# A change to a kernel

A Trainium2 kernel in Tile. Each change is traced through the code before it is run; then its result is given, and at the end why.

## The inputs

From the reference program:

~~~python
kernel_name = 'mk_flamingo_gated_d1_seqx_r2_0bf9e9'
~~~

The reference program's inputs, by name, type and shape:

~~~text
x: float32 [16, 256, 1024]
ctx_512: float32 [16, 256, 256]
g_xattn: float32 [1]
g_ffn: float32 [1]
L0_ffn_w_cls: float32 [64, 1024]
L0_ffn_bias: float32 [64]
L0_ffn_w_gate_up: float32 [32, 1024, 1024]
L0_ffn_w_down: float32 [32, 512, 1024]
~~~

## The kernel

This version passes the check below. Parts that the changes do not touch are left out, as marked.

~~~python
import math
from contextlib import ExitStack
import concourse.bacc as bacc
import concourse.bass as bass
import concourse.tile as tile
from concourse import bass_utils, mybir
from concourse._compat import with_exitstack
F16 = mybir.dt.float16
F32 = mybir.dt.float32
I32 = mybir.dt.int32
AF = mybir.ActivationFunctionType
ALU = mybir.AluOpType
AX = mybir.AxisListType
PSUM = bass.MemoryType.PSUM
DRAM = bass.MemoryType.DRAM
P = 128
B, S, H = 16, 256, 1024
CT = 256
QH, KV, D, G = 32, 8, 32, 4
T = B * S
NT = T // P
E, Z, TOPK = 32, 32, 8
NE = E + Z
I = 512
CAP = 512
NB = CAP // P
HC = H // P
IC = I // P
ROW = H + E
# ... lines 30 to 36 stand in the diff
    xf = x.rearrange("b s h -> (b s) h")
    cp = ctx.enter_context(tc.tile_pool(name="cp", bufs=1))
    dp = ctx.enter_context(tc.tile_pool(name="dp", bufs=1, space=DRAM))
    sp = ctx.enter_context(tc.tile_pool(name="shared", bufs=1))
    stg = [sp.tile([P, 4096], F32, name=f"stg{i}") for i in range(3)]
# ... lines 42 to 232 stand in the diff
                    for a, w in ((ph, 0), (ph, 1), (pl, 0)):
                        for k in range(2):
# ... lines 235 to 335 stand in the diff
            t = stg[q].rearrange("p (c a f) -> p c a f", c=HC, a=2)
            for a in range(2):
                nc.sync.dma_start(t[:, :, a, :], w_gu[e].rearrange("(c p) f -> p c f", p=P)[
                    :, :, a * I + q * 256 : a * I + q * 256 + 256])
        else:
            nc.sync.dma_start(stg[2].rearrange("p (c h) -> p c h", c=IC),
                              w_dn[e].rearrange("(c p) h -> p c h", p=P))
    def convert(e):
        for q in range(3):
            w = wd[e % 2] if q == 2 else wg[(1 + 2 * e + q) % 3]
            ex.setdefault(e, {}).setdefault("w", []).append(w)
            for k in range(4):
                src = stg[q][:, k * 1024 : k * 1024 + 1024]
                h = w[:, k * 1024 : k * 1024 + 1024]
                l = w[:, 4096 + k * 1024 : 5120 + k * 1024]
                nc.scalar.mul(h, src, WS)
                nc.vector.scalar_tensor_tensor(l, src, WS, h, op0=ALU.mult, op1=ALU.subtract)
# ... lines 353 to 376 stand in the diff
    rp = ctx.enter_context(tc.tile_pool(name="rpool", bufs=3))
    ap = ctx.enter_context(tc.tile_pool(name="apool", bufs=1))
    tp = ctx.enter_context(tc.tile_pool(name="tpool", bufs=2))
    ps_g = ctx.enter_context(tc.tile_pool(name="ps_g", bufs=2, space=PSUM))
    ps_y = ctx.enter_context(tc.tile_pool(name="ps_y", bufs=1, space=PSUM))
    ctx.enter_context(tc.manual_schedule())
    jt = cp.tile([P, NB, E], F32, name="jt")
    ridx = cp.tile([P, NB, E], I32, name="ridx")
    def locate(e0, e1):
        es = slice(e0, e1)
        for bk in range(NB):
            cmp = tp.tile([P, NT, e1 - e0], F16, tag="cg", name="cmp")
            nc.vector.tensor_scalar(cmp, incl[:, 1:, es], slot[:, bk : bk + 1], None, op0=ALU.is_le)
            nc.vector.reduce_sum(jt[:, bk, es], cmp.rearrange("p j e -> p e j"), axis=AX.X)
        nc.vector.tensor_scalar_min(jt[:, :, es], jt[:, :, es], float(NT - 1))
        nc.vector.tensor_add(ridx[:, :, es], jt[:, :, es], erow[:, es].unsqueeze(1).to_broadcast([P, NB, e1 - e0]))
    nbf = cp.tile([1, 2, E], F32, name="nbf")
    nbi = cp.tile([1, 2, E], I32, name="nbi")
    def sizes():
        for i, steps in enumerate((range(P, CAP, P), SIZES[:-1])):
            k = len(steps)
            lim = tp.tile([1, k], F32, tag="tk", name="lim")
            for n, v in enumerate(steps):
                nc.gpsimd.memset(lim[:, n : n + 1], float(v))
            gt = tp.tile([1, E, k], F32, tag="cg", name="gt")
            nc.vector.tensor_tensor(gt, incl[0:1, NT].unsqueeze(2).to_broadcast([1, E, k]),
                                    lim.unsqueeze(1).to_broadcast([1, E, k]), op=ALU.is_gt)
            nc.vector.reduce_sum(nbf[:, i], gt, axis=AX.X)
        nc.vector.tensor_copy(nbi, nbf)
    ET = mybir.EngineType
    ENGINES = (ET.PE, ET.Activation, ET.DVE, ET.Pool, ET.SP)
    FETCHERS = (ET.Pool, ET.SP)
    def reg(e, i, engines, n):
        return nc.values_load(nbi[0:1, i, e : e + 1], engines=engines, min_val=0, max_val=n - 1)
    def index(v, engines):
        return {k: v for k in engines}
    def seek(e):
        cg = tp.tile([P, NB, P], F32, tag="cg", name="cg")
        for bk in range(NB):
            nc.gpsimd.indirect_dma_start(
                out=cg[:, bk], out_offset=None, in_=cum,
                in_offset=bass.IndirectOffsetOnAxis(ap=ridx[:, bk, e : e + 1], axis=0),
                bounds_check=E * NT - 1, oob_is_err=False)
        ex.setdefault(e, {})["cg"] = cg
    def find(e):
        cg = ex[e]["cg"]
        nc.vector.tensor_tensor(cg, cg, slot.unsqueeze(2).to_broadcast([P, NB, P]), op=ALU.is_le)
        tk = tp.tile([P, NB], F32, tag="tk", name="tk")
        nc.vector.reduce_sum(tk, cg, axis=AX.X)
        nc.vector.scalar_tensor_tensor(tk, jt[:, :, e], float(P), tk, op0=ALU.mult, op1=ALU.add)
        pd = tp.tile([P, NB], F32, tag="pd", name="pd")
        nc.vector.tensor_scalar(pd, tk, float(T), slot[:, 0:1], op0=ALU.is_ge, op1=ALU.mult)
        ti = tp.tile([P, NB], I32, tag="ti", name="ti", bufs=4)
        nc.vector.tensor_add(ti, tk, pd)
        ex[e]["ti"] = ti
    def fetch(e):
        s = ex[e]
        xT = xb[e % 2].rearrange("p (c t) -> p c t", c=2 * HC)
        sw = tp.tile([P, NB], F32, tag="sw", name="sw", bufs=3)
        s.update(xT=xT, sw=sw)
        for arm in tc.Switch(index(reg(e, 0, FETCHERS, NB), FETCHERS), NB):
            gs = []
            for bk in range(arm + 1):
                g = rp.tile([P, ROW], F32, tag="g", name="g")
                nc.gpsimd.indirect_dma_start(
                    out=g, out_offset=None, in_=xg,
                    in_offset=bass.IndirectOffsetOnAxis(ap=s["ti"][:, bk : bk + 1], axis=0),
                    bounds_check=T + P - 1, oob_is_err=False)
                gh = g.bitcast(F16)
                for u in range(2):
                    nc.sync.dma_start_transpose(xT[:, u * HC : u * HC + HC, bk * P : bk * P + P],
                                                gh[:, u * H : u * H + H])
                gs.append(g)
                if bk >= 1:
                    nc.gpsimd.tensor_copy(sw[:, bk - 1 : bk], gs[bk - 1][:, H + e : H + e + 1])
            nc.gpsimd.tensor_copy(sw[:, arm : arm + 1], gs[arm][:, H + e : H + e + 1])
    def down(e, bk, M, y, cs=range(IC)):
        s = ex[e]
        dh = s["w"][2][:, :4096].rearrange("p (c h) -> p c h", c=IC)
        dl = s["w"][2][:, 4096:].rearrange("p (c h) -> p c h", c=IC)
        bs = slice(bk * P, bk * P + M)
        for c in cs:
            for i, (a, w) in enumerate(((ah, dh), (ah, dl), (al, dh))):
                for hf in range(2):
                    nc.tensor.matmul(y[:M, hf], a[:, c, bs], w[:, c, hf * 512 : hf * 512 + 512],
                                     start=c == 0 and i == 0, stop=c == IC - 1 and i == 2)
        if IC - 1 not in cs:
            return
        ys = tp.tile([P, H], F32, tag="ys", name="ys")
        nc.scalar.activation(ys[:M, :512], y[:M, 0], AF.Copy, scale=s["sw"][:M, bk : bk + 1])
        nc.vector.tensor_scalar_mul(ys[:M, 512:], y[:M, 1], s["sw"][:M, bk : bk + 1])
        nc.gpsimd.indirect_dma_start(
            out=out, out_offset=bass.IndirectOffsetOnAxis(ap=s["ti"][:M, bk : bk + 1], axis=0),
            in_=ys[:M], in_offset=None, compute_op=ALU.add)
    yt = [ps_y.tile([P, 2, 512], F32, name=f"y{i}") for i in range(2)]
    ah = ap.tile([P, IC, CAP], F16, name="ah")
    al = ap.tile([P, IC, CAP], F16, name="al")
    def expert(e, N, side):
        s = ex[e]
        xT = s["xT"]
        wh = [w[:, :4096].rearrange("p (c a f) -> p c a f", c=HC, a=2) for w in s["w"][:2]]
        wl = [w[:, 4096:].rearrange("p (c a f) -> p c a f", c=HC, a=2) for w in s["w"][:2]]
        pieces = TUNE["pc"][min(N // 64 - 1, 3) - 1]
        for j in range(IC):
            gu = []
            for a in range(2):
# ... lines 483 to 485 left out
                for c in range(HC):
                    for w, u in ((wh, 0), (wh, 1), (wl, 0)):
                        nc.tensor.matmul(g[:, :N], w[j // 2][:, c, a, fs], xT[:, u * HC + c, :N],
                                         start=m == 0, stop=m == 3 * HC - 1)
                        m += 1
                gu.append(g)
            for _ in range(pieces[j]):
                next(side, None)
            sl = tp.tile([P, CAP], F32, tag="sl", name="sl")
            nc.scalar.activation(sl[:, :N], gu[0][:, :N], AF.Silu, scale=1.0 / WS)
            nc.vector.scalar_tensor_tensor(sl[:, :N], gu[1][:, :N], 1.0 / WS, sl[:, :N], op0=ALU.mult, op1=ALU.mult)
            nc.vector.tensor_copy(ah[:, j, :N], sl[:, :N])
            split_lo(nc.vector, al[:, j, :N], sl[:, :N], ah[:, j, :N])
# ... lines 499 to 501 left out
        down(e, 0, P, yt[0], range(TUNE["c0"]))
# ... lines 503 to 511 left out
    locate(2, E)
# ... lines 513 to 516 left out
    for e in range(ne):
        if e + 1 < ne:
            ex[e + 1]["na"] = reg(e + 1, 1, ENGINES, len(SIZES))
        for arm in tc.Switch(index(ex[e]["na"], ENGINES), len(SIZES), hint=f"size{e}" if e and TUNE["hint"] else None):
            if e + 1 < ne:
                ex.setdefault(e + 1, {}).pop("w", None)
            side = convert(e + 1) if e + 1 < ne else iter(())
            expert(e, SIZES[arm], side)
        if e + 2 < ne and TUNE["fp"] == 0:
            fetch(e + 2)
        if e + 1 < ne and TUNE["hint"]:
            tc.switch_hint(index(ex[e + 1]["na"], ENGINES), len(SIZES), f"size{e + 1}")
        for i in range(TUNE["post"]):
            next(side, None)
        if e + 2 < ne and TUNE["fp"] == 1:
            fetch(e + 2)
        down(e, 0, P, yt[0], range(TUNE["c0"], IC))
        for _ in side:
# ... lines 535 to 540 left out
def kernel(x, ctx_512, g_xattn, g_ffn, L0_ffn_w_cls, L0_ffn_bias, L0_ffn_w_gate_up, L0_ffn_w_down, nb=B, moe=True, ne=E):
    arrays = {
        "x": x, "ctx_512": ctx_512, "g_xattn": g_xattn, "g_ffn": g_ffn, "w_cls": L0_ffn_w_cls,
        "bias": L0_ffn_bias, "w_gate_up": L0_ffn_w_gate_up, "w_down": L0_ffn_w_down,
# ... lines 545 to 547 left out
    out = nc.dram_tensor("out", (T + P, H), F32, kind="ExternalOutput").ap()
    with tile.TileContext(nc) as tc:
        block_kernel(tc, ap["x"], ap["ctx_512"], ap["g_xattn"], ap["g_ffn"], ap["w_cls"], ap["bias"],
                     ap["w_gate_up"], ap["w_down"], out, nb=nb, moe=moe, ne=ne)
    res = bass_utils.run_bass_kernel_spmd(nc, [arrays], core_ids=[0])
    return res.results[0]["out"][:T].reshape(B, S, H)
~~~

## The check

Each version is built for the chip and then run in the instruction-level simulator with its race detector on. The run must end, and the outputs must be finite and agree with the reference within bounds. A version can fail by a data race, a semaphore race, a deadlock, NaN or inf, wrong values, a read of memory that it has not written, or a refusal by the build. The simulator fills memory that was never written with NaN and refuses most reads of bytes that still belong to an earlier tile. Tile gives a tile its slot at its first write; tiles of one tag take their slots in the order in which the code first writes them, while other ready work may be reordered; a deadlock over slots is found when the kernel is built. The race detector takes semaphore waits and drains, with what follows from them, as order. Queue order serves between TensorE's matmuls and transposes, except in the row-tile case below; on another engine it does not order a compute instruction's write after an earlier compute instruction's read, whatever the distance. It also counts as data races, when nothing orders them, two engines on one PSUM bank and 32-partition quadrant, reads included; two matmuls from different row tiles of one tiling mode into one bank and quadrant; and two Pool instructions in which different Q7 cores both read or both write the same 16 partitions, the cores being counted from each operand's start partition. A wait on an engine's compute instruction covers its earlier compute instructions. Most reads of SBUF or PSUM bytes last written under another tensor's name are refused, padding included.

## Change 1, to the kernel above

~~~diff
--- before.py
+++ after.py
@@ -30,7 +30,12 @@
 WS = 64.0
 SIZES = (128, 160, 192, 256, 320, 384, 448, 512)
 EPS = 1e-5
-TUNE = dict(fp=0, hint=0, pc=((0, 3, 3, 2), (2, 2, 2, 2), (1, 3, 3, 1)), c0=2, post=4, hi=(), lo=(), r=(0, 0), q=(1, 1), x=0)
+TUNE = dict(man=0, fp=0, hint=1, pc=((0, 3, 3, 2), (2, 2, 2, 2), (1, 3, 3, 1)), c0=2, post=4, hi=(), lo=(), r=(0, 0), q=(1, 1),
+            lx=-16, lc=-16, lk=-12, ls=(-14, -13, -12, -11), ln=(-10, -6), lh=(-8, -2), ll=(-7, -1),
+            mn=(8, 0), mt=(10, 0), mp=(10, 4), F=16, sv=3, sw=4,
+            rs=(35, 36, 37, 39), rn=(40, 47), rh=(43, 49), rl=(44, 50), rg=(54, 54), rnv=(), lnv=(), lhv=(), rhv=(), dup=0,
+            rt=(55, 55, 56, 56, 57, 57, 57, 58), zw=-3, zz=-2,
+            cl=(8, 9, 48), cv=(30, 31, 32, 33, 34, 35, 36, 37, 60, 61, 62, 63))
 @with_exitstack
 def block_kernel(ctx, tc, x, ctxv, g_xattn, g_ffn, w_cls, bias, w_gu, w_dn, out, nb=B, moe=True, ne=E):
     nc = tc.nc
@@ -42,191 +47,229 @@
     wg = [sp.tile([P, 8192], F16, name=f"wg{i}") for i in range(3)]
     wd = [sp.tile([P, 8192], F16, name=f"wd{i}") for i in range(2)]
     xb = [sp.tile([P, 8192], F16, name=f"xb{i}") for i in range(2)]
-    actx = ExitStack()
-    atp = actx.enter_context(tc.tile_pool(name="atp", bufs=1))
     xg = dp.tile([T + P, ROW], F32, name="xg")
     cum = dp.tile([E * NT, P], F32, name="cum")
-    ones_h = atp.tile([P, P], F16, name="ones_h")
-    nc.gpsimd.memset(ones_h, 1.0)
-    tri = atp.tile([P, P], F16, name="tri")
-    nc.gpsimd.affine_select(tri, ones_h, pattern=[[1, P]], compare_op=ALU.is_ge,
-                            fill=0.0, base=0, channel_multiplier=-1)
-    ident = atp.tile([P, P], F16, name="ident")
-    nc.gpsimd.affine_select(ident, tri, pattern=[[-1, P]], compare_op=ALU.is_ge,
-                            fill=0.0, base=0, channel_multiplier=1)
-    bias_b = atp.tile([P, NE], F32, name="bias_b")
-    nc.sync.dma_start(bias_b, bias.rearrange("(o n) -> o n", o=1).to_broadcast([P, NE]))
     tg = cp.tile([P, 2], F32, name="tg")
-    nc.sync.dma_start(tg[:, 0:1], g_xattn.rearrange("(o n) -> o n", o=1).to_broadcast([P, 1]))
-    nc.sync.dma_start(tg[:, 1:2], g_ffn.rearrange("(o n) -> o n", o=1).to_broadcast([P, 1]))
-    nc.scalar.activation(tg, tg, AF.Tanh)
     gscale = cp.tile([P, 1], F32, name="gscale")
-    nc.vector.tensor_scalar_mul(gscale, tg[:, 1:2], 1.5 / WS)
     incl = cp.tile([P, NT + 1, E], F32, name="incl")
-    nc.vector.memset(incl[:, 0], 0.0)
-    bcol = atp.tile([E, B + 1], F32, name="bcol")
-    nc.vector.memset(bcol[:, 0:1], 0.0)
     sloti = cp.tile([P, NB], I32, name="sloti")
-    nc.gpsimd.iota(sloti, pattern=[[P, NB]], base=0, channel_multiplier=1)
     slot = cp.tile([P, NB], F32, name="slot")
-    nc.vector.tensor_copy(slot, sloti)
     erowi = cp.tile([P, E], I32, name="erowi")
-    nc.gpsimd.iota(erowi, pattern=[[NT, E]], base=0, channel_multiplier=0)
     erow = cp.tile([P, E], F32, name="erow")
-    nc.vector.tensor_copy(erow, erowi)
-    wch = atp.tile([P, HC, NE], F16, name="wch")
-    wcl = atp.tile([P, HC, NE], F16, name="wcl")
-    with tc.tile_pool(name="wp", bufs=1) as wp:
-        wc = wp.tile([NE, H], F32, name="wc")
-        nc.sync.dma_start(wc, w_cls)
-        h16 = wp.tile([NE, H], F16, name="h16")
-        nc.scalar.mul(h16, wc, WS)
-        l16 = wp.tile([NE, H], F16, name="l16")
-        nc.vector.scalar_tensor_tensor(l16, wc, WS, h16, op0=ALU.mult, op1=ALU.subtract)
-        nc.sync.dma_start_transpose(wch, h16)
-        nc.sync.dma_start_transpose(wcl, l16)
-        zt = wp.tile([P, ROW], F32, name="zt")
-        nc.vector.memset(zt, 0.0)
-        nc.sync.dma_start(xg[T:, :], zt)
-        zf = wp.tile([P, H], F32, name="zf")
-        nc.gpsimd.memset(zf, 0.0)
-        nc.sync.dma_start(out[T:, :], zf)
+    actx = ExitStack()
+    if TUNE["man"]:
+        actx.enter_context(tc.manual_schedule())
+    atp = actx.enter_context(tc.tile_pool(name="atp", bufs=1))
     p2 = actx.enter_context(tc.tile_pool(name="p2", bufs=2))
     p3 = actx.enter_context(tc.tile_pool(name="p3", bufs=3))
     ps_s = actx.enter_context(tc.tile_pool(name="ps_s", bufs=2, space=PSUM))
     ps_t = actx.enter_context(tc.tile_pool(name="ps_t", bufs=2, space=PSUM))
     ps_o = actx.enter_context(tc.tile_pool(name="ps_o", bufs=1, space=PSUM))
     ps_m = actx.enter_context(tc.tile_pool(name="ps_m", bufs=1, space=PSUM))
+    ones_h = atp.tile([P, P], F16, name="ones_h")
+    tri = atp.tile([P, P], F16, name="tri")
+    ident = atp.tile([P, P], F16, name="ident")
+    bias_b = atp.tile([P, NE], F32, name="bias_b")
+    bcol = atp.tile([E, B + 1], F32, name="bcol")
+    wch = atp.tile([P, HC, NE], F16, name="wch")
+    wcl = atp.tile([P, HC, NE], F16, name="wcl")
+    mhalf = atp.tile([P, 2], F32, name="mhalf")
     qsrcs = [stg[0].bitcast(F16)[:, i * 4096 : i * 4096 + 4096].rearrange("p (h c) -> p h c", h=QH) for i in range(2)]
     ksrcs = [stg[1].bitcast(F16)[:, i * 2048 : i * 2048 + 2048].rearrange("p (j k c) -> p j k c", j=2, k=KV)
              for i in range(2)]
     cts = [stg[1][:, 2048 + i * 512 : 2560 + i * 512].rearrange("p (j k d) -> p j k d", j=2, k=KV) for i in range(2)]
-    xns = [stg[1][:, 3072:], stg[2][:, 3072:]]
-    pfs = [stg[2][:, i * 1024 : i * 1024 + 1024].rearrange("p (g s) -> p g s", g=G) for i in range(3)]
+    xn1 = stg[1][:, 3072:]
+    pfs = [stg[2][:, i * 1024 : i * 1024 + 1024].rearrange("p (g s) -> p g s", g=G) for i in range(4)]
     qTs = [w.rearrange("p (h s) -> p h s", h=QH) for w in wg]
     quarters = [w[:, i * 2048 : i * 2048 + 2048] for w in wd for i in range(4)]
-    phs = [quarters[i].rearrange("p (k g s) -> p k g s", k=2, g=G) for i in (0, 1, 4)]
-    pls = [quarters[i].rearrange("p (k g s) -> p k g s", k=2, g=G) for i in (2, 3, 5)]
+    phs = [quarters[i].rearrange("p (k g s) -> p k g s", k=2, g=G) for i in (0, 2, 4)]
+    pls = [quarters[i].rearrange("p (k g s) -> p k g s", k=2, g=G) for i in (1, 3, 5)]
     kT2 = atp.tile([P, KV, S], F16, name="kT2")
     kTs = [quarters[6].rearrange("p (k s) -> p k s", k=KV), quarters[7].rearrange("p (k s) -> p k s", k=KV), kT2]
     xts = [w.bitcast(F32)[:, i * 2048 : i * 2048 + 2048].rearrange("p (j h) -> p j h", j=2) for w in xb for i in range(2)]
-    vs = []
-    for i in range(3):
-        vv = atp.tile([P, 2, KV, 2, D + 1], F16, name=f"vv{i}")
-        nc.gpsimd.memset(vv[:, :, :, 0, D : D + 1], 1.0)
-        nc.gpsimd.memset(vv[:, :, :, 1, D : D + 1], 0.0)
-        vs.append(vv)
-    for i in range(2):
-        nc.gpsimd.memset(ksrcs[i][:, :, :, 96:128], 0.0)
-        nc.gpsimd.memset(ksrcs[i][:, :, :, 96:97], 1.0)
-        nc.gpsimd.memset(qsrcs[i][:, :, 96:128], 0.0)
-    mhalf = atp.tile([P, 2], F32, name="mhalf")
-    nc.gpsimd.memset(mhalf, -0.5)
+    vs = [atp.tile([P, 2, KV, 2, D + 1], F16, name=f"vv{i}") for i in range(3)]
+    ISQ = 1.0 / math.sqrt(D)
+    LAST = nb - 1
+    state = {}
+    events = []
+    def at(when, fn, sub=5):
+        events.append((when, sub, len(events), fn))
+    def constants():
+        nc.gpsimd.memset(mhalf, -0.5)
+        for i in range(2):
+            nc.gpsimd.memset(ksrcs[i][:, :, :, 96:128], 0.0)
+            nc.gpsimd.memset(ksrcs[i][:, :, :, 96:97], 1.0)
+        for i in range(2):
+            nc.gpsimd.memset(qsrcs[i][:, :, 64:128], 0.0)
+        nc.gpsimd.memset(ones_h, 1.0)
+        nc.gpsimd.affine_select(tri, ones_h, pattern=[[1, P]], compare_op=ALU.is_ge,
+                                fill=0.0, base=0, channel_multiplier=-1)
+        nc.gpsimd.affine_select(ident, tri, pattern=[[-1, P]], compare_op=ALU.is_ge,
+                                fill=0.0, base=0, channel_multiplier=1)
+        for vv in vs:
+            nc.gpsimd.memset(vv[:, :, :, 0, D : D + 1], 1.0)
+            nc.gpsimd.memset(vv[:, :, :, 1, D : D + 1], 0.0)
+        nc.gpsimd.iota(sloti, pattern=[[P, NB]], base=0, channel_multiplier=1)
+        nc.gpsimd.iota(erowi, pattern=[[NT, E]], base=0, channel_multiplier=0)
+    def gates():
+        nc.sync.dma_start(tg[:, 0:1], g_xattn.rearrange("(o n) -> o n", o=1).to_broadcast([P, 1]))
+        nc.sync.dma_start(tg[:, 1:2], g_ffn.rearrange("(o n) -> o n", o=1).to_broadcast([P, 1]))
+        nc.sync.dma_start(bias_b, bias.rearrange("(o n) -> o n", o=1).to_broadcast([P, NE]))
+        nc.scalar.activation(tg, tg, AF.Tanh)
+    def router_weights():
+        wc = stg[2][:NE, :H]
+        h16, l16 = [stg[2][:NE, H + 512 * i : H + 512 * i + 512].bitcast(F16) for i in range(2)]
+        nc.sync.dma_start(wc, w_cls)
+        nc.scalar.mul(h16, wc, WS)
+        nc.vector.scalar_tensor_tensor(l16, wc, WS, h16, op0=ALU.mult, op1=ALU.subtract)
+        nc.sync.dma_start_transpose(wch, h16)
+        nc.sync.dma_start_transpose(wcl, l16)
+    def zeros():
+        zt = wg[2].bitcast(F32)[:, :ROW]
+        nc.gpsimd.memset(zt, 0.0)
+        nc.sync.dma_start(xg[T:, :], zt)
+        nc.sync.dma_start(out[T:, :], zt[:, :H])
+        nc.vector.memset(incl[:, 0], 0.0)
+        nc.vector.memset(bcol[:, 0:1], 0.0)
+        nc.vector.tensor_scalar_mul(gscale, tg[:, 1:2], 1.5 / WS)
+        nc.vector.tensor_copy(slot, sloti)
+        nc.vector.tensor_copy(erow, erowi)
     def split_lo(eng, lo, full, hi):
         eng.tensor_sub(lo, full, hi)
-    def ln_stats(xt, tagp):
-        st = p3.tile([P, 2, 2, 6], F32, tag=tagp + "st", name="st")
-        mv = p3.tile([P, 2, 2], F32, tag=tagp + "mv", name="mv")
-        for j in range(2):
+    def norm(eng, xn, x, r, nm):
+        if eng is nc.scalar:
+            eng.activation(xn, x, AF.Identity, bias=nm, scale=r)
+        else:
+            eng.tensor_scalar(xn, x, r, nm, op0=ALU.mult, op1=ALU.add)
+    def layernorm(s, xt, when, t0, tagp):
+        def stats(j):
+            if j == 0:
+                s[tagp + "st"] = p2.tile([P, 2, 2, 6], F32, tag=tagp + "st", name="st")
             for c in range(2):
-                nc.vector.bn_stats(st[:, j, c, :], xt[:, j, c * 512 : c * 512 + 512])
-            nc.vector.bn_aggr(mv[:, j, :], st[:, j])
-        v = p3.tile([P, 2], F32, tag=tagp + "v", name="v")
-        nc.vector.tensor_scalar_add(v, mv[:, :, 1], EPS)
-        y = p3.tile([P, 2], F32, tag=tagp + "y", name="y")
-        nc.gpsimd.tensor_tensor(y, v, mhalf, op=ALU.pow)
-        yield
-        yield
-        t = p3.tile([P, 2], F32, tag=tagp + "t", name="t")
-        nc.vector.scalar_tensor_tensor(t, y, -0.5, y, op0=ALU.mult, op1=ALU.mult)
-        nc.vector.tensor_mul(t, t, v)
-        nc.vector.scalar_tensor_tensor(y, t, 1.5, y, op0=ALU.add, op1=ALU.mult)
-        nm = p3.tile([P, 2], F32, tag=tagp + "m", name="nm")
-        nc.vector.scalar_tensor_tensor(nm, mv[:, :, 0], -1.0, y, op0=ALU.mult, op1=ALU.mult)
-        return y, nm
-    HI_DVE, LO_DVE = TUNE["hi"], TUNE["lo"]
-    LO_ROUTE, LO_Q, ADD_X = [[nc.vector, nc.gpsimd][i] for i in TUNE["r"]], [[nc.vector, nc.gpsimd][i] for i in TUNE["q"]], [nc.vector, nc.gpsimd][TUNE["x"]]
-    ISQ = 1.0 / math.sqrt(D)
-    state = {}
+                nc.vector.bn_stats(s[tagp + "st"][:, j, c, :], xt[:, j, c * 512 : c * 512 + 512])
+        def power():
+            mv = s[tagp + "mv"] = p2.tile([P, 2, 2], F32, tag=tagp + "mv", name="mv")
+            for j in range(2):
+                nc.vector.bn_aggr(mv[:, j, :], s[tagp + "st"][:, j])
+            v = s[tagp + "v"] = p2.tile([P, 2], F32, tag=tagp + "v", name="v")
+            nc.vector.tensor_scalar_add(v, mv[:, :, 1], EPS)
+            y = s[tagp + "r"] = p2.tile([P, 2], F32, tag=tagp + "y", name="y")
+            nc.gpsimd.tensor_tensor(y, v, mhalf, op=ALU.pow)
+        def newton():
+            v, y = s[tagp + "v"], s[tagp + "r"]
+            t = p2.tile([P, 2], F32, tag=tagp + "t", name="t")
+            nc.vector.scalar_tensor_tensor(t, y, -0.5, y, op0=ALU.mult, op1=ALU.mult)
+            nc.vector.tensor_mul(t, t, v)
+            nc.vector.scalar_tensor_tensor(y, t, 1.5, y, op0=ALU.add, op1=ALU.mult)
+            nm = s[tagp + "nm"] = p2.tile([P, 2], F32, tag=tagp + "m", name="nm")
+            nc.vector.scalar_tensor_tensor(nm, s[tagp + "mv"][:, :, 0], -1.0, y, op0=ALU.mult, op1=ALU.mult)
+        at(when + t0[0], lambda: stats(0))
+        at(when + t0[1], lambda: stats(1))
+        at(when + t0[2], power)
+        at(when + t0[3], newton)
     def stage_load(b):
-        xt = xts[b % 4]
-        nc.sync.dma_start(xt, x[b].rearrange("(j p) h -> p j h", p=P))
-        ct = cts[b % 2]
-        nc.sync.dma_start(ct.rearrange("p j k d -> p j (k d)"), ctxv[b].rearrange("(j p) c -> p j c", p=P))
-        ks = ksrcs[b % 2]
-        vv = vs[b % 3]
-        kT = kTs[b % 3]
-        qT = qTs[b % 3]
-        state[b] = dict(xt=xt, vv=vv, kT=kT, qT=qT)
-        yield
-        nc.scalar.copy(vv[:, :, :, 0, :D], ct)
-        nc.vector.tensor_sub(vv[:, :, :, 1, :D], ct, vv[:, :, :, 0, :D])
-        nc.vector.tensor_copy(ks[:, :, :, 0:32], vv[:, :, :, 0, :D])
-        nc.vector.tensor_copy(ks[:, :, :, 32:64], vv[:, :, :, 0, :D])
-        nc.vector.tensor_copy(ks[:, :, :, 64:96], vv[:, :, :, 1, :D])
-        for j in range(2):
-            nc.sync.dma_start_transpose(kT[:, :, j * P : j * P + P], ks[:, j].rearrange("p k c -> p (k c)"))
-        yield
-        r, nm = yield from ln_stats(xt, "a")
-        yield
-        for j in range(2):
-            xn = xns[j].rearrange("p (h d) -> p h d", h=QH)
-            nc.scalar.activation(xns[j], xt[:, j], AF.Identity,
-                                 bias=nm[:, j : j + 1], scale=r[:, j : j + 1])
+        xt, ct, ks = xts[b % 4], cts[b % 2], ksrcs[b % 2]
+        vv, kT, qT = vs[b % 3], kTs[b % 3], qTs[b % 3]
+        s = state[b] = dict(xt=xt, vv=vv, kT=kT, qT=qT)
+        fast = b == 0
+        def fetch_x():
+            for j in range(2):
+                nc.sync.dma_start(xt[:, j], x[b, j * P : j * P + P])
+        def fetch_c():
+            nc.sync.dma_start(ct.rearrange("p j k d -> p j (k d)"), ctxv[b].rearrange("(j p) c -> p j c", p=P))
+        def keys():
+            nc.scalar.copy(vv[:, :, :, 0, :D], ct)
+            nc.vector.tensor_sub(vv[:, :, :, 1, :D], ct, vv[:, :, :, 0, :D])
+            nc.vector.tensor_copy(ks[:, :, :, 0:32], vv[:, :, :, 0, :D])
+            nc.vector.tensor_copy(ks[:, :, :, 32:64], vv[:, :, :, 0, :D])
+            nc.vector.tensor_copy(ks[:, :, :, 64:96], vv[:, :, :, 1, :D])
+            for j in range(2):
+                nc.sync.dma_start_transpose(kT[:, :, j * P : j * P + P], ks[:, j].rearrange("p k c -> p (k c)"))
+        def scaled(j):
+            eng = nc.vector if fast and j or j in TUNE["lnv"] else nc.scalar
+            norm(eng, xn1, xt[:, j], s["ar"][:, j : j + 1], s["anm"][:, j : j + 1])
+        def high(j):
+            xn = xn1.rearrange("p (h d) -> p h d", h=QH)
+            if fast and j or j in TUNE["lhv"]:
+                nc.vector.tensor_copy(qsrcs[j][:, :, 0:32], xn)
+            else:
+                nc.scalar.copy(qsrcs[j][:, :, 0:32], xn)
+        def low(j):
+            xn = xn1.rearrange("p (h d) -> p h d", h=QH)
             qs = qsrcs[j]
-            nc.scalar.copy(qs[:, :, 0:32], xn)
-            nc.vector.tensor_copy(qs[:, :, 64:96], qs[:, :, 0:32])
-            split_lo(LO_Q[j], qs[:, :, 32:64], xn, qs[:, :, 0:32])
+            split_lo(nc.vector if fast else [nc.vector, nc.gpsimd][TUNE["q"][j]], qs[:, :, 32:64], xn, qs[:, :, 0:32])
+            if not TUNE["dup"]:
+                nc.vector.tensor_copy(qs[:, :, 64:96], qs[:, :, 0:32])
             for c in range(4):
                 nc.sync.dma_start_transpose(qT[:, c * 8 : c * 8 + 8, j * P : j * P + P],
                                             qs[:, c * 8 : c * 8 + 8, :].rearrange("p h c -> p (h c)"))
-            yield
-            yield
+            if TUNE["dup"]:
+                nc.sync.dma_start(qT[64:96, :, j * P : j * P + P], qT[0:32, :, j * P : j * P + P])
+        L = 16 * b
+        at(L + TUNE["lx"], fetch_x)
+        at(L + TUNE["lc"], fetch_c)
+        layernorm(s, xt, L, TUNE["ls"], "a")
+        at(L + TUNE["lk"], keys)
+        for j in range(2):
+            at(L + TUNE["ln"][j], lambda j=j: scaled(j))
+            at(L + TUNE["lh"][j], lambda j=j: high(j))
+            at(L + TUNE["ll"][j], lambda j=j: low(j))
     def stage_max(b):
         s = state[b]
         qT, kT = s["qT"], s["kT"]
+        def maxima(q, j, h2):
+            if h2 == 0 and j == 0:
+                s["rm"] = p2.tile([P, 2, 16], F32, tag="rm", name="rm")
+            sc = ps_s.tile([P, 2, S], F32, tag="sc", name="sc")
+            for u in range(2):
+                h = 16 * q + 2 * h2 + u
+                nc.tensor.matmul(sc[:, u, :], qT[:96, h, j * P : j * P + P], kT[:96, h // G, :],
+                                 start=True, stop=True)
+            nc.vector.reduce_max(s["rm"][:, j, 2 * h2 : 2 * h2 + 2], sc, axis=AX.X)
+        def negate(q):
+            rmh = p2.tile([P, 2, 16], F16, tag="rmh", name="rmh")
+            nc.vector.tensor_scalar_mul(rmh, s["rm"], -1.0)
+            s["rmh"] = rmh
+        def turn(q):
+            rmT = s["rmT"] = ps_m.tile([16, 2, P], F16, tag="m", name="rmT")
+            for j in range(2):
+                nc.tensor.transpose(rmT[:, j, :], s["rmh"][:, j, :], ident)
+        def place(q):
+            rmS = p2.tile([16, 2, P], F16, tag="rmS", name="rmS")
+            nc.vector.tensor_copy(rmS, s["rmT"])
+            nc.sync.dma_start(qT[96:97, 16 * q : 16 * q + 16, :], rmS.rearrange("h j s -> h (j s)"))
+        M = 16 * b
         for q in range(2):
-            rm = p2.tile([P, 2, 16], F32, tag="rm", name="rm")
-            for h2 in range(8):
-                for j in range(2):
-                    sc = ps_s.tile([P, 2, S], F32, tag="sc", name="sc")
-                    for u in range(2):
-                        h = 16 * q + 2 * h2 + u
-                        nc.tensor.matmul(sc[:, u, :], qT[:96, h, j * P : j * P + P], kT[:96, h // G, :],
-                                         start=True, stop=True)
-                    nc.vector.reduce_max(rm[:, j, 2 * h2 : 2 * h2 + 2], sc, axis=AX.X)
-                if h2 < 7:
-                    yield
-            rmh = p2.tile([P, 2, 16], F16, tag="rmh", name="rmh")
-            nc.vector.tensor_scalar_mul(rmh, rm, -1.0)
-            rmT = ps_m.tile([16, 2, P], F16, tag="m", name="rmT")
-            for j in range(2):
-                nc.tensor.transpose(rmT[:, j, :], rmh[:, j, :], ident)
-            rmS = p2.tile([16, 2, P], F16, tag="rmS", name="rmS")
-            nc.vector.tensor_copy(rmS, rmT)
-            nc.sync.dma_start(qT[96:97, 16 * q : 16 * q + 16, :], rmS.rearrange("h j s -> h (j s)"))
-            yield
+            for j in range(2):
+                for h2 in range(8):
+                    n = 16 * q + 8 * j + h2
+                    at(M + n // 2, lambda q=q, j=j, h2=h2: maxima(q, j, h2), 1 + 2 * (n % 2))
+            at(M + 8 * q + TUNE["mn"][0], lambda q=q: negate(q), TUNE["mn"][1])
+            at(M + 8 * q + TUNE["mt"][0], lambda q=q: turn(q), TUNE["mt"][1])
+            at(M + 8 * q + TUNE["mp"][0], lambda q=q: place(q), TUNE["mp"][1])
     def stage_soft(b):
         s = state[b]
         qT, kT, vv, xt = s["qT"], s["kT"], s["vv"], s["xt"]
-        def probs(c, ph, pl):
-            for k in range(2):
-                st = ps_t.tile([P, G, S], F32, tag="st", name="st")
-                for u in range(2):
-                    nc.tensor.matmul(st[:, 2 * u : 2 * u + 2, :], kT[:97, c, k * P : k * P + P],
-                                     qT[:97, c * G + 2 * u : c * G + 2 * u + 2, :], start=True, stop=True)
-                pf = pfs[(16 * b + 2 * c + k) % 3]
-                nc.scalar.activation(pf, st, AF.Exp, scale=ISQ)
-                i = 2 * c + k
-                if i in HI_DVE:
-                    nc.vector.tensor_copy(ph[:, k], pf)
-                else:
-                    nc.scalar.activation(ph[:, k], st, AF.Exp, scale=ISQ)
-                split_lo(nc.vector if i in LO_DVE else nc.gpsimd, pl[:, k], pf, ph[:, k])
-                if k == 0:
-                    yield
-        def values(c, ph, pl):
-            o = ps_o.tile([P, 2, G, D + 1], F32, tag="o", name="o")
+        def scores(i):
+            c, k = i // 2, i % 2
+            st = s["st", i] = ps_t.tile([P, G, S], F32, tag="st", name="st")
+            for u in range(2):
+                nc.tensor.matmul(st[:, 2 * u : 2 * u + 2, :], kT[:97, c, k * P : k * P + P],
+                                 qT[:97, c * G + 2 * u : c * G + 2 * u + 2, :], start=True, stop=True)
+        def probs(i):
+            c, k = i // 2, i % 2
+            n = KV * b + c
+            pf, ph, pl, st = pfs[(2 * n + k) % 4], phs[n % 3], pls[n % 3], s.pop(("st", i))
+            nc.scalar.activation(pf, st, AF.Exp, scale=ISQ)
+            if i in TUNE["hi"]:
+                nc.vector.tensor_copy(ph[:, k], pf)
+            else:
+                nc.scalar.activation(ph[:, k], st, AF.Exp, scale=ISQ)
+            split_lo(nc.vector if i in TUNE["lo"] else nc.gpsimd, pl[:, k], pf, ph[:, k])
+        def values(c):
+            n3 = (KV * b + c) % 3
+            ph, pl = phs[n3], pls[n3]
+            o = s["o"] = ps_o.tile([P, 2, G, D + 1], F32, tag="o", name="o")
             for j in range(2):
                 for g in range(G):
                     n = 0
@@ -235,101 +278,132 @@
                             nc.tensor.matmul(o[:, j, g, :], a[:, k, g, j * P : j * P + P], vv[:, k, c, w, :],
                                              start=n == 0, stop=n == 5)
                             n += 1
+        def weigh(c):
+            o = s["o"]
             rc = p3.tile([P, 2, G], F32, tag="rc", name="rc")
             nc.vector.reciprocal(rc, o[:, :, :, D])
-            nc.vector.tensor_scalar_mul(rc, rc, tg[:, 0:1])
-            t1 = p2.tile([P, 2, G, D], F32, tag="t1", name="t1")
+            t1 = s["t1"] = p2.tile([P, 2, G, D], F32, tag="t1", name="t1")
             nc.vector.tensor_mul(t1, o[:, :, :, :D], rc.unsqueeze(3).to_broadcast([P, 2, G, D]))
+        def add(c):
             cs = slice(c * P, c * P + P)
-            ADD_X.tensor_add(xt[:, :, cs], xt[:, :, cs], t1.rearrange("p j g d -> p j (g d)"))
-        prev = None
+            nc.vector.scalar_tensor_tensor(xt[:, :, cs], s["t1"].rearrange("p j g d -> p j (g d)"), tg[:, 0:1],
+                                           xt[:, :, cs], op0=ALU.mult, op1=ALU.add)
+        def store():
+            nc.sync.dma_start(out[b * S : b * S + S, :].rearrange("(j p) h -> p j h", p=P), xt)
+        F = 16 * b + TUNE["F"]
+        for i in range(16):
+            at(F + i - 1, lambda i=i: scores(i), 2)
+            at(F + i, lambda i=i: probs(i), 2)
         for c in range(KV):
-            ph, pl = phs[(KV * b + c) % 3], pls[(KV * b + c) % 3]
-            yield from probs(c, ph, pl)
-            if prev:
-                values(c - 1, *prev)
-            prev = ph, pl
-            yield
-        values(KV - 1, *prev)
-        nc.sync.dma_start(out[b * S : b * S + S, :].rearrange("(j p) h -> p j h", p=P), xt)
+            at(F + 2 * c + TUNE["sv"], lambda c=c: values(c), 4)
+            at(F + 2 * c + TUNE["sw"], lambda c=c: weigh(c), 2)
+            at(F + 2 * c + TUNE["sw"], lambda c=c: add(c), 4)
+        at(F + 14 + TUNE["sw"] + 1, store)
     def stage_route(b):
-        x1 = state[b]["xt"]
-        r2, nm2 = yield from ln_stats(x1, "b")
-        yield
-        rws, hTs = [], []
-        for j in range(2):
-            xn = p3.tile([P, H], F32, tag="xh", name="xn2")
-            nc.scalar.activation(xn, x1[:, j], AF.Identity, bias=nm2[:, j : j + 1], scale=r2[:, j : j + 1])
-            rw = p2.tile([P, ROW], F32, tag="row", name="row")
-            row = rw.bitcast(F16)
-            nc.scalar.copy(row[:, :H], xn)
-            split_lo(LO_ROUTE[j], row[:, H : 2 * H], xn, row[:, :H])
-            hT = p3.tile([P, 2 * HC, P], F16, tag="xh", name="hT")
+        s = state[b]
+        x1 = s["xt"]
+        last = b == LAST
+        s["rw"], s["hT"], s["xn"] = [None] * 2, [None] * 2, [None] * 2
+        def scaled(j):
+            s["xn"][j] = p3.tile([P, H], F32, tag="xh", name="xn2")
+            eng = nc.vector if last and j or j in TUNE["rnv"] else nc.scalar
+            norm(eng, s["xn"][j], x1[:, j], s["br"][:, j : j + 1], s["bnm"][:, j : j + 1])
+        def high(j):
+            rw = s["rw"][j] = p2.tile([P, H], F32, tag="row", name="row")
+            if j in TUNE["rhv"]:
+                nc.vector.tensor_copy(rw.bitcast(F16)[:, :H], s["xn"][j])
+            else:
+                nc.scalar.copy(rw.bitcast(F16)[:, :H], s["xn"][j])
+        def low(j):
+            row = s["rw"][j].bitcast(F16)
+            split_lo(nc.vector if last else [nc.vector, nc.gpsimd][TUNE["r"][j]], row[:, H : 2 * H], s["xn"][j], row[:, :H])
+            hT = s["hT"][j] = p3.tile([P, 2 * HC, P], F16, tag="xh", name="hT")
             for u in range(2):
                 nc.sync.dma_start_transpose(hT[:, u * HC : u * HC + HC, :], row[:, u * H : u * H + H])
-            rws.append(rw)
-            hTs.append(hT)
-            yield
-        yield
-        yield
-        lg = ps_m.tile([P, 2, NE], F32, tag="m", name="lg")
-        for j in range(2):
+            t = 2 * b + j
+            nc.sync.dma_start(xg[t * P : t * P + P, :H], s["rw"][j])
+        def logits(j):
+            if j == 0:
+                s["lg"] = ps_m.tile([P, 2, NE], F32, tag="m", name="lg")
             n = 0
             for c in range(HC):
                 for u, w in ((0, wch), (0, wcl), (1, wch)):
-                    nc.tensor.matmul(lg[:, j], hTs[j][:, u * HC + c], w[:, c, :], start=n == 0, stop=n == 3 * HC - 1)
+                    nc.tensor.matmul(s["lg"][:, j], s["hT"][j][:, u * HC + c], w[:, c, :],
+                                     start=n == 0, stop=n == 3 * HC - 1)
                     n += 1
-        yield
-        mx = p2.tile([P, 2], F32, tag="mx", name="mx")
-        nc.vector.reduce_max(mx, lg, axis=AX.X)
-        nc.vector.tensor_scalar_mul(mx, mx, -1.0 / WS)
-        sc = p2.tile([P, 2, NE], F32, tag="scr", name="scr", bufs=1)
-        se = p2.tile([P, 2], F32, tag="se", name="se")
+        def softmax():
+            lg = s["lg"]
+            mx = p2.tile([P, 2], F32, tag="mx", name="mx")
+            nc.vector.reduce_max(mx, lg, axis=AX.X)
+            nc.vector.tensor_scalar_mul(mx, mx, -1.0 / WS)
+            s["mx"] = mx
+        def exps():
+            lg, mx = s["lg"], s["mx"]
+            sc = s["sc"] = p2.tile([P, 2, NE], F32, tag="scr", name="scr", bufs=1)
+            se = s["se"] = p2.tile([P, 2], F32, tag="se", name="se")
+            for j in range(2):
+                nc.scalar.activation(sc[:, j], lg[:, j], AF.Exp, bias=mx[:, j : j + 1], scale=1.0 / WS,
+                                     accum_out=se[:, j : j + 1])
+        def scored():
+            sc, se = s["sc"], s["se"]
+            nc.vector.reciprocal(se, se)
+            nc.vector.tensor_mul(sc, sc, se.unsqueeze(2).to_broadcast([P, 2, NE]))
+            zz = s["zz"] = p2.tile([P, 2, NE], F32, tag="zz", name="zz", bufs=1)
+            nc.vector.tensor_add(zz, sc, bias_b.unsqueeze(1).to_broadcast([P, 2, NE]))
+        def topk():
+            zz = s["zz"]
+            m8 = p2.tile([P, 2, 8], F32, tag="m8", name="m8")
+            zr = p2.tile([P, 2, NE], F32, tag="zr", name="zr", bufs=1)
+            for j in range(2):
+                nc.vector.max(m8[:, j], zz[:, j])
+            for j in range(2):
+                nc.vector.match_replace(zr[:, j], m8[:, j], zz[:, j], -3e38)
+            mk = s["mk"] = p2.tile([P, 2, NE], F16, tag="mk", name="mk", bufs=1)
+            nc.vector.tensor_tensor(mk, zr, zz, op=ALU.not_equal)
+        def counts():
+            mk = s["mk"]
+            cT = ps_m.tile([E, 2, P], F32, tag="m", name="cT")
+            nc.tensor.matmul(cT[:, 0], mk[:, 0, :E], tri, start=True, stop=True)
+            nc.tensor.matmul(cT[:, 1], mk[:, 0, :E], ones_h, start=True, stop=False)
+            nc.tensor.matmul(cT[:, 1], mk[:, 1, :E], tri, start=False, stop=True)
+            cS = p2.tile([E, 2, P], F32, tag="cS", name="cS", bufs=1)
+            nc.vector.tensor_scalar_add(cS, cT, bcol[:, b : b + 1])
+            nc.vector.tensor_copy(bcol[:, b + 1 : b + 2], cS[:, 1, P - 1 : P])
+            nc.sync.dma_start(cum.rearrange("(e j) p -> e j p", j=NT)[:, 2 * b : 2 * b + 2, :], cS)
+        def totals():
+            mk = s["mk"]
+            tt = ps_m.tile([P, 2, E], F32, tag="m", name="tt")
+            nc.tensor.matmul(tt[:, 0], ones_h, mk[:, 0, :E], start=True, stop=True)
+            for j in range(2):
+                nc.tensor.matmul(tt[:, 1], ones_h, mk[:, j, :E], start=j == 0, stop=j == 1)
+            nc.vector.tensor_add(incl[:, 2 * b + 1 : 2 * b + 3, :], tt,
+                                 incl[:, 2 * b : 2 * b + 1, :].to_broadcast([P, 2, E]))
+        def chosen():
+            sc = s["sc"]
+            nc.vector.tensor_mul(sc, sc, s["mk"])
+            sm = s["sm"] = p2.tile([P, 2, 2], F32, tag="sm", name="sm")
+            nc.vector.reduce_sum(sm, sc.rearrange("p j (a e) -> p j a e", a=2), axis=AX.X)
+            f = s["f"] = p2.tile([P, 2], F32, tag="f", name="f")
+            nc.vector.scalar_tensor_tensor(f, sm[:, :, 0], 1e-20, sm[:, :, 1], op0=ALU.add, op1=ALU.add)
+            nc.vector.reciprocal(f, f)
+        def weights():
+            sm, f = s["sm"], s["f"]
+            g = p2.tile([P, 2], F32, tag="gz", name="g")
+            nc.vector.scalar_tensor_tensor(g, sm[:, :, 1], 1.5, f, op0=ALU.mult, op1=ALU.mult)
+            nc.vector.tensor_scalar_mul(f, f, gscale)
+            nc.vector.scalar_tensor_tensor(f, g, 1.0, f, op0=ALU.add, op1=ALU.mult)
+            wt = p2.tile([P, 2, E], F32, tag="wt", name="wt")
+            nc.vector.tensor_mul(wt, s["sc"][:, :, :E], f.unsqueeze(2).to_broadcast([P, 2, E]))
+            nc.sync.dma_start(xg[b * S : b * S + S, H:].rearrange("(j p) e -> p j e", p=P), wt)
+        R = 16 * b
+        layernorm(s, x1, R, TUNE["rs"], "b")
         for j in range(2):
-            nc.scalar.activation(sc[:, j], lg[:, j], AF.Exp, bias=mx[:, j : j + 1], scale=1.0 / WS,
-                                 accum_out=se[:, j : j + 1])
-        yield
-        nc.vector.reciprocal(se, se)
-        nc.vector.tensor_mul(sc, sc, se.unsqueeze(2).to_broadcast([P, 2, NE]))
-        zz = p2.tile([P, 2, NE], F32, tag="zz", name="zz", bufs=1)
-        nc.vector.tensor_add(zz, sc, bias_b.unsqueeze(1).to_broadcast([P, 2, NE]))
-        m8 = p2.tile([P, 2, 8], F32, tag="m8", name="m8")
-        zr = p2.tile([P, 2, NE], F32, tag="zr", name="zr", bufs=1)
-        for j in range(2):
-            nc.vector.max(m8[:, j], zz[:, j])
-            nc.vector.match_replace(zr[:, j], m8[:, j], zz[:, j], -3e38)
-        mk = p2.tile([P, 2, NE], F16, tag="mk", name="mk", bufs=1)
-        nc.vector.tensor_tensor(mk, zr, zz, op=ALU.not_equal)
-        cT = ps_m.tile([E, 2, P], F32, tag="m", name="cT")
-        nc.tensor.matmul(cT[:, 0], mk[:, 0, :E], tri, start=True, stop=True)
-        nc.tensor.matmul(cT[:, 1], mk[:, 0, :E], ones_h, start=True, stop=False)
-        nc.tensor.matmul(cT[:, 1], mk[:, 1, :E], tri, start=False, stop=True)
-        cS = p2.tile([E, 2, P], F32, tag="cS", name="cS", bufs=1)
-        nc.vector.tensor_scalar_add(cS, cT, bcol[:, b : b + 1])
-        nc.vector.tensor_copy(bcol[:, b + 1 : b + 2], cS[:, 1, P - 1 : P])
-        nc.sync.dma_start(cum.rearrange("(e j) p -> e j p", j=NT)[:, 2 * b : 2 * b + 2, :], cS)
-        tt = ps_m.tile([P, 2, E], F32, tag="m", name="tt")
-        nc.tensor.matmul(tt[:, 0], ones_h, mk[:, 0, :E], start=True, stop=True)
-        for j in range(2):
-            nc.tensor.matmul(tt[:, 1], ones_h, mk[:, j, :E], start=j == 0, stop=j == 1)
-        nc.vector.tensor_add(incl[:, 2 * b + 1 : 2 * b + 3, :], tt,
-                             incl[:, 2 * b : 2 * b + 1, :].to_broadcast([P, 2, E]))
-        yield
-        nc.vector.tensor_mul(sc, sc, mk)
-        sm = p2.tile([P, 2, 2], F32, tag="sm", name="sm")
-        nc.vector.reduce_sum(sm, sc.rearrange("p j (a e) -> p j a e", a=2), axis=AX.X)
-        f = p2.tile([P, 2], F32, tag="f", name="f")
-        nc.vector.scalar_tensor_tensor(f, sm[:, :, 0], 1e-20, sm[:, :, 1], op0=ALU.add, op1=ALU.add)
-        nc.vector.reciprocal(f, f)
-        g = p2.tile([P, 2], F32, tag="gz", name="g")
-        nc.vector.scalar_tensor_tensor(g, sm[:, :, 1], 1.5, f, op0=ALU.mult, op1=ALU.mult)
-        nc.vector.tensor_scalar_mul(f, f, gscale)
-        nc.vector.scalar_tensor_tensor(f, g, 1.0, f, op0=ALU.add, op1=ALU.mult)
-        for j in range(2):
-            t = 2 * b + j
-            nc.vector.tensor_scalar_mul(rws[j][:, H:], sc[:, j, :E], f[:, j : j + 1])
-            nc.sync.dma_start(xg[t * P : t * P + P, :], rws[j])
-        yield
+            at(R + TUNE["rn"][j], lambda j=j: scaled(j))
+            at(R + TUNE["rh"][j], lambda j=j: high(j))
+            at(R + TUNE["rl"][j], lambda j=j: low(j))
+            at(R + TUNE["rg"][j], lambda j=j: logits(j))
+        for fn, when in zip((softmax, exps, scored, topk, counts, totals, chosen, weights), TUNE["rt"]):
+            at(R + when, fn)
     ex = {}
     def load(e, q):
         if q < 2:
@@ -353,24 +427,23 @@
                 if k == 3 and e + 1 < ne:
                     load(e + 1, q)
                 yield
-    for b in range(-2, nb + 1):
-        work = []
-        if 0 <= b < nb:
-            work.append(stage_soft(b))
-        if 0 <= b + 1 < nb:
-            work.append(stage_max(b + 1))
-        if 0 <= b + 2 < nb:
-            work.append(stage_load(b + 2))
-        if 0 <= b - 1 < nb:
-            work.append(stage_route(b - 1))
-        if moe and b == nb:
-            load(0, 2)
-            work.append(convert(0))
-        while work:
-            work = [w for w in work if next(w, 1) is None]
-        if moe and b == nb - 3:
-            load(0, 0)
-            load(0, 1)
+    at(-100, constants)
+    at(-100, gates, 6)
+    at(TUNE["zw"], router_weights)
+    at(TUNE["zz"], zeros)
+    for b in range(nb):
+        stage_load(b)
+        stage_max(b)
+        stage_soft(b)
+        stage_route(b)
+    side = convert(0)
+    if moe:
+        for q in range(3):
+            at(16 * nb + TUNE["cl"][q], lambda q=q: load(0, q))
+        for when in TUNE["cv"]:
+            at(16 * nb + when, lambda: next(side))
+    for _, _, _, fn in sorted(events, key=lambda v: v[:3]):
+        fn()
     actx.close()
     if not moe:
         return
~~~

### Trace

1. Hunks in order.
 - `TUNE`: timetable keys are added, and `hint=0` becomes `hint=1`; `fp`, `pc`, `c0`, `post`, `q`, `r` stay the same.
 - Setup: writes move into `constants`, `gates`, `router_weights`, `zeros`. Pool `wp` is gone; its tiles become slices of `stg[2]` and `wg[2]`. `xns` becomes one `xn1` in `stg[1]`, `pfs` has four slices, and `phs`/`pls` are permuted.
 - Stages: the generators become events `(when, sub, index)`. `row` shrinks to H words, a tile `wt` is added, and the layernorm tags move to p2.
 - Driver: events are sorted and run; `convert(0)` is stepped by twelve events.

2. Sort order. `sorted(events, key=lambda v: v[:3])` has a unique index, so functions are never compared. `man=0` leaves Tile's dependency tracking and scheduler in charge, so program order defines meaning. Each producer must therefore precede its consumer in the list.

3. Setup bytes. `router_weights` (time -3) uses `stg[2][:64, :1024]` for `wc`, and words 1024:1536 and 1536:2048 viewed as 1024 F16 each. The three are disjoint. `pfs` first writes `stg[2]` at F=16. `zt` takes the first 1056 words of `wg[2]` at -2; `qTs[2]` is first written at 32-7=25. Names stay `stg2` and `wg2`, so no bytes change tensor. `zeros` reads `tg`, `sloti`, `erowi`, all written at -100. `wch` and `bias_b` precede their first reads at 54 and 56. Closed.

4. Load stage, b=0: `fetch_x` -16, `fetch_c` -16, stats -14 and -13, power -12, keys -12, newton -11, scaled(0) -10, high -8, low -7, scaled(1) -6, high -2, low -1. Can the single `xn1` be overwritten early? scaled(1) at -6 follows low(0) at -7, and the next batch's scaled(0) at 6 follows low(1) at -1. Columns 64:96 of `qsrcs` are zeroed and then copied, since `dup=0`; 32:64 comes from `split_lo`, and 96:128 from the memset. No unwritten column enters the transpose.

5. Rotating buffers, general b. `xts[b%4]`: b+4's fetch falls at 16b+48, while `scaled(1)` of route, the last reader, is at 16b+47; the store is at 16b+35. `qTs[b%3]`: next write 16b+41, last score 16b+30. `kTs`: next write 16b+36 against 16b+30. `vs`: 16b+36 against values(7) at 16b+33. All have the right order, and Tile supplies the waits.

6. Max stage. n runs 0..31, at 16b+n//2, sub 1 or 3. The last of q=0 is n=15 at 16b+7 sub 3; `negate(0)` is at 16b+8 sub 0; n=16 replaces `s["rm"]` at 16b+8 sub 1. So the replacement is after the read. `turn` is at +10 sub 0 and `place` at +10 sub 4. For q=1 these are +18. Scores for heads 16 and up start with i=8 at 16b+23, and i=0 is at 16b+15 after `place(0)` at +10. Row 96 is therefore placed before each use.

7. PSUM tag "m" has one slot; can its users interleave into a slot cycle? Modulo 16: lg is written at 54 (6) and read at 55 (7); cT, then tt, sit inside 57 (9); rmT lives at 10 sub 0..4 and at 2 sub 0..4. At 10 sub 0 the functions of time 9 are done. Every user ends before the next begins. Closed.

8. Scores and outputs. At time F+i, `probs(i)` has index lower than `scores(i+1)` with equal sub 2, so at most two `st` tiles live in two slots. At the batch edge, probs(15) at F+15 has an earlier index than the next batch's scores(0). `o`: values(c) at F+2c+3, weigh at F+2c+4, values(c+1) at F+2c+5; the edge is F+18 before F+19. `phs[n%3]` is rewritten at F+2c, while values of n-3 ran at F+2c-3. Quarters 0..5 hold ph/pl and 6, 7 hold kT, disjoint. PSUM: 2+4+1+1 = 8 banks, unchanged. In `o` each six-matmul group finishes before the next `start`, which clears only bits and not data, as the Trainium skill's PSUM page says.

9. Arithmetic. `rc` lost the factor `tg[:, 0:1]`; `add` applies it: `op0=ALU.mult, op1=ALU.add` gives t1·tg + xt. Same value, and exact in-place addressing. The operands are SBUF with a [P,1] F32 pointer scalar, legal on VectorE. The last add is at 16b+34 sub 4, route stats at +35. Sound.

10. Route. Tag "xh" with three slots sees xn0 (40–44), hT0 (44–54), xn1 (47–50), hT1 (50–54), next xn0 at 56. hT1 needs xn0 released: 44 < 50. The next xn0 needs xn1 released: 50 < 56. No cycle. `row` uses two slots, each drained soon after its write. Does a weight column go missing now that `rw` has no E tail? `wt` is sent to `xg[b * S : b * S + S, H:]` and covers it; row t·P+p matches `(j p)` with t=2b+j. The pad rows come from `zt`, full ROW. Every byte that `fetch` gathers has a writer.

11. One-slot tags `scr`, `zz`, `zr`, `mk`, `cS`: live 55..58 at most, next use 16 later. bcol column b is written by the previous batch's counts, column 0 by `zeros`.

12. `convert(0)`: twelve `cv` steps equal 3·4 yields, so `next` never raises StopIteration, and all three `w` are appended. Loads are at 264, 265, 304. qsrcs ends at 239, `stg[1]` likewise, pfs at 271. The first converts at 286 write `wg[1]`; `wg[2]`'s last batch is 14. `wd[0]` is written from 316, its last reader being at 273. Closed; `side` is rebound only after the event loop.

13. SBUF, bytes per partition. Shared 163840; cp at this point 4524; atp 13580; p3 about 12384; p2 about 15700. With the 1536 of `jt`, `ridx`, `nbf` and `nbi`, which `cp` also holds, that is about 211564 of about 212,800, plus 32-byte padding of small tiles, so it fits closely. Relative to the passing code: `row` -256, `wt` +512, layernorm tags from three slots to two: st -192, and ten small tags of one 32-byte slot each -320. Net -256, and the old `wp` was freed before p2 opened. So the footprint shrinks, and space cannot be the new failure.

14. `hint=1`. `tc.switch_hint(index(ex[e + 1]["na"], ENGINES), ...)` runs after `fetch(e + 2)`, whose own Switch is closed, and after `na` is loaded for all five engines. The next Switch takes the same name `size{e+1}`, the same register map and the same count; e=0 has none. Between them the printed lines hold only `next(side)`, `down` and the side drain; lines 535 to 540 are left out. The Trainium skill does not say how a switch hint behaves. The arms and data are unchanged.

15. Engines. With `last` or `fast`, `norm` for j=1 uses `nc.vector.tensor_scalar` with two F32 [P,1] pointers, legal. Pool only touches SBUF, every Pool operand starts at partition 0, and transposes all go from SP, so no second transposing stream arises.

16. Weighing. No fault follows from the printed lines. The riskiest new access is the split `xg` row, closed by the `wt` DMA to `H:`. The remaining risk is the newly enabled switch hint and the slice-level `bitcast`, neither shown to be wrong. A pass is expected.

Verdict before the run: it passes the check (chance of passing: 81 in 100).

### Result

The version passed the check.

## Why change 1 passed

A near version deadlocked:

~~~text
DeadlockException: Deadlock detected!
Tile rmT_1980 (needed by I-1981, InstMatmult from kernel.py::230) is waiting for a slot of tag 'm' of pool 'ps_m' (bufs=1); all of that tag's slots are held by lg_1851.
If the tiles on a line above must be live at the same time, raise bufs= for their tag or give some of them another tag.
  line 607, in kernel: with tile.TileContext(nc) as tc:
~~~

From that version to this one (the hunks that bear on the fault; 12 others are left out):

~~~diff
--- before.py
+++ after.py
@@ -31,9 +31,9 @@
 SIZES = (128, 160, 192, 256, 320, 384, 448, 512)
 EPS = 1e-5
-TUNE = dict(fp=0, hint=1, pc=((0, 3, 3, 2), (2, 2, 2, 2), (1, 3, 3, 1)), c0=2, post=4, hi=(), lo=(), r=(0, 0), q=(1, 1),
-            lx=-24, lc=-22, lk=-20, ls=(-18, -17, -16, -15), ln=(-14, -6), lh=(-10, -2), ll=(-9, -1),
-            mn=(8, 0), mp=(9, 0), F=11, sv=3, sw=4,
-            rs=(30, 31, 32, 34), rn=(35, 43), rh=(39, 47), rl=(40, 48), rg=(45, 52), rnv=(),
-            rt=(53, 54, 55, 56, 57, 58, 59), zw=-3, zz=-2,
+TUNE = dict(man=0, fp=0, hint=1, pc=((0, 3, 3, 2), (2, 2, 2, 2), (1, 3, 3, 1)), c0=2, post=4, hi=(), lo=(), r=(0, 0), q=(1, 1),
+            lx=-16, lc=-16, lk=-12, ls=(-14, -13, -12, -11), ln=(-10, -6), lh=(-8, -2), ll=(-7, -1),
+            mn=(8, 0), mt=(10, 0), mp=(10, 4), F=16, sv=3, sw=4,
+            rs=(35, 36, 37, 39), rn=(40, 47), rh=(43, 49), rl=(44, 50), rg=(54, 54), rnv=(), lnv=(), lhv=(), rhv=(), dup=0,
+            rt=(55, 55, 56, 56, 57, 57, 57, 58), zw=-3, zz=-2,
             cl=(8, 9, 48), cv=(30, 31, 32, 33, 34, 35, 36, 37, 60, 61, 62, 63))
 @with_exitstack
@@ -57,6 +57,7 @@
     erowi = cp.tile([P, E], I32, name="erowi")
     erow = cp.tile([P, E], F32, name="erow")
-    ctx.enter_context(tc.manual_schedule())
     actx = ExitStack()
+    if TUNE["man"]:
+        actx.enter_context(tc.manual_schedule())
     atp = actx.enter_context(tc.tile_pool(name="atp", bufs=1))
     p2 = actx.enter_context(tc.tile_pool(name="p2", bufs=2))
@@ -226,7 +230,9 @@
             rmh = p2.tile([P, 2, 16], F16, tag="rmh", name="rmh")
             nc.vector.tensor_scalar_mul(rmh, s["rm"], -1.0)
+            s["rmh"] = rmh
+        def turn(q):
             rmT = s["rmT"] = ps_m.tile([16, 2, P], F16, tag="m", name="rmT")
             for j in range(2):
-                nc.tensor.transpose(rmT[:, j, :], rmh[:, j, :], ident)
+                nc.tensor.transpose(rmT[:, j, :], s["rmh"][:, j, :], ident)
         def place(q):
             rmS = p2.tile([16, 2, P], F16, tag="rmS", name="rmS")
@@ -240,4 +246,5 @@
                     at(M + n // 2, lambda q=q, j=j, h2=h2: maxima(q, j, h2), 1 + 2 * (n % 2))
             at(M + 8 * q + TUNE["mn"][0], lambda q=q: negate(q), TUNE["mn"][1])
+            at(M + 8 * q + TUNE["mt"][0], lambda q=q: turn(q), TUNE["mt"][1])
             at(M + 8 * q + TUNE["mp"][0], lambda q=q: place(q), TUNE["mp"][1])
     def stage_soft(b):
~~~

The tag `"m"` in `ps_m` has `bufs=1` and serves `lg`, `cT`, `tt` and `rmT`. The easiest break is an `rmT` first written between the two halves of `lg`.

The near version does this. `rg=(45,52)` writes `lg` for batch 0 at 45 and again at 52, while `mn=(8, 0)` with the transpose inside `negate` makes batch 2's q=1 `rmT` at 32+8+8=48. The message says that the tile `rmT_1980` waits for tag 'm', held by `lg_1851`; that this is the 48 against 45..52 pair is likely, since ids are not dated. That version also had `tc.manual_schedule()` before the attention part, so the second half of `lg` apparently stayed behind the waiting transpose.

Here `rg=(54,54)` and both readers at 55 close `lg` in two time steps, 6 and 7 modulo 16. `counts` and `totals` run at 57, which is 9. `turn`, split from `negate`, starts `rmT` at 10 and 2 (sub 0), and `place` ends it at sub 4. No user overlaps another. `man=0` also leaves that part to the scheduler; either change alone is not run.

The deciding rule is the message's: a tag's tiles live together must fit its `bufs`.

On a chip. No chip run of this version is shown, and a pass in the simulator leaves that open.

The trace in hindsight. The forecast was right. Step 7 decided it: it laid the single slot's users on the clock modulo 16 (`lg` at 6 and 7, `cT` and `tt` at 9, `rmT` at 10 and 2), and recounting from `rg`, `rt`, `mt` and `mp` gives the same. One sentence of step 14 is false: between the hint and the next Switch the printed lines hold more than `next(side)`, `down` and the side drain, because the next pass of the loop first runs `ex[e + 1]["na"] = reg(e + 1, 1, ENGINES, len(SIZES))`, a register load on all five engines, while a further expert remains; the pass shows that it did no harm here. Step 13 recounts to about 212 KB with a net change of -256 bytes. Step 14 rested on left-out lines 535 to 540 and on unstated hint behaviour; the pass settles in the simulator that `hint=1` and the `bitcast` slices build and run.

To carry over. When a timetable is re-timed over a tag with `bufs=1`, list each user's first write and last read modulo the period. Check that no other user's first write falls between them, above all where one tile is written by two separately timed events.
